# A change to a kernel

A Trainium2 kernel in raw Bass for eight cores. Each change is traced through the code before it is run; then its result is given, and at the end why.

## The inputs

From the reference program:

~~~python
kernel_name = 'mk_hybrid_d1_jaxref_r8_827d92'
~~~

The reference program's inputs, by name, type and shape, before any split over the cores:

~~~text
L0_attn_a_x: float32 [2, 1024, 128]
L0_attn_a_Wq: float32 [128, 128]
L0_attn_a_bq: float32 [128]
L0_attn_a_Wkd: float32 [128, 64]
L0_attn_a_bkd: float32 [64]
L0_attn_a_Wku: float32 [32, 256]
L0_attn_a_bku: float32 [256]
L0_attn_a_Wo: float32 [128, 128]
L0_attn_a_bo: float32 [128]
L0_attn_b_W_q: float32 [128, 128]
L0_attn_b_W_k: float32 [128, 128]
L0_attn_b_W_v: float32 [128, 128]
L0_attn_b_W_o: float32 [128, 128]
L0_attn_b_W_down_kv: float32 [128, 32]
L0_attn_b_W_up_k: float32 [32, 128]
L0_attn_b_W_up_v: float32 [32, 128]
L0_ffn_gate_w: float32 [64, 128]
L0_ffn_gate_bias: float32 [64]
L0_ffn_eg_w: float32 [64, 64, 128]
L0_ffn_eu_w: float32 [64, 64, 128]
L0_ffn_ed_w: float32 [64, 128, 64]
L0_ffn_sg_w: float32 [128, 128]
L0_ffn_su_w: float32 [128, 128]
L0_ffn_sd_w: float32 [128, 128]
~~~

## The kernel

This version passes the check below. Parts that the changes do not touch are left out, as marked.

~~~python
from collections import namedtuple
from contextlib import ExitStack
import concourse.bass as bass
from concourse import mybir
F32 = mybir.dt.float32
BF16 = mybir.dt.bfloat16
F16 = mybir.dt.float16
ALU = mybir.AluOpType
ACT = mybir.ActivationFunctionType
AX = mybir.AxisListType
U32 = mybir.dt.uint32
P = 128
B, T, C, H = 2, 1024, 128, 16
D = C // H
CORES = 8
KT = T // P
OWN = B * KT // CORES
PAIRS_OF_TILES = KT // OWN
HG = 4
NG = H // HG
BANK = 512
E, I, TOPK, GROUPS, TOPG = 64, 64, 6, 8, 4
PAIRS = E // 2
LAT = 32
# ... lines 25 to 27 left out
TERMS = 3
# ... lines 29 to 39 left out
class Phase:
    def __init__(self, nc, whole, scope, label, like=None):
        self.nc, self.whole, self.scope, self.label = nc, whole, scope, label
        self.sems, self.like = {}, like.sems if like else {}
    def sem(self, *names):
        for n in names:
            if n not in self.sems:
                self.sems[n] = self.like[n] if n in self.like else \
                    self.whole.enter_context(self.nc.semaphore(f"{n}_{self.label}"))
        made = [self.sems[n] for n in names]
        return made if len(made) > 1 else made[0]
    def sb(self, name, shape, dt):
        return self.scope.enter_context(self.nc.sbuf_tensor(f"{name}_{self.label}", shape, dt))
def clear_semaphores(sp, phases):
    numbers = sorted({s.num for ph in phases for s in ph.sems.values()})
    first = numbers[0]
    for n, after in zip(numbers, numbers[1:] + [None]):
        if after != n + 1:
            sp.sem_clear(range(first, n + 1))
            first = after
def kernel_program(nc, ins, spread, out):
    with ExitStack() as whole:
        def keep(s, shape, dt):
            return whole.enter_context(nc.sbuf_tensor(s, shape, dt))
        ps = whole.enter_context(nc.psum_tensor("ps", [P, 8 * BANK], F32))
        def bank(i, n=1):
            return ps[:, i * BANK:(i + n) * BANK]
        phases = {}
        def phase(label, scope, like=None):
            phases[label] = Phase(nc, whole, scope, label, phases.get(like))
            return phases[label]
        row = lambda a: a.rearrange("(o n) -> o n", o=1)
        first = {"ident": (ins["ident"], [P, P], F32), "factors": (ins["factors"], [P, 16], F32),
                 "wq": (ins["wq"], [P, NG, P], F32), "qk_bias": (ins["qk_bias"], [P, 4 * NG], F32),
                 "wkd": (ins["wkd"], [P, 2, LROWS], F32), "bkd": (ins["bkd"], [LROWS, 2], F32),
                 "wku": (ins["wku"], [LROWS, NG * P + C], F32),
                 "bv": (row(ins["bv"]).broadcast_to([P, C]), [P, C], F32)}
        later = {"ident_h": (ins["ident_h"], [P, P], F16),
# ... lines 78 to 87 left out
        w = {key: keep(f"w_{key}", shape, dt) for group in (first, later) for key, (_, shape, dt) in group.items()}
        x_tok = keep("x_tok", [P, KT, C], F32)
        v_group = keep("v_group", [P, KT, NG, HG, 32], F32)
        wh = keep("wh", [P, PAIRS + 1, 3 * P], F16)
        wl = keep("wl", [P, PAIRS + 1, 3 * P], F16)
        ident_loaded, first_loaded, later_loaded, second_loaded = (
            whole.enter_context(nc.semaphore(s)) for s in ("ident_loaded", "first_loaded", "later_loaded", "second_loaded"))
        attn_first = keep("attn_tok", [P, KT, NG, HG, D], F32)
        x_halves = keep("x_halves", [P, 2, T], F16)
        xh, xl = x_halves[:, 0, :], x_halves[:, 1, :]
        begun = keep("first_weight_halves", [P, KT // 2, 2, E], F16)
        begun_score = keep("first_weights", [P, KT // 2, E], F32)
        with ExitStack() as layer:
            def lb(s, shape, dt):
                return layer.enter_context(nc.sbuf_tensor(s, shape, dt))
            q_stack = lb("q_stack", [P, 2 * NG, HG, BANK], F16)
            k_stack = lb("k_stack", [P, NG, T], F16)
            with ExitStack() as scope:
                xnT = scope.enter_context(nc.sbuf_tensor("xnT_1", [P, T], F32))
                q_flat = scope.enter_context(nc.sbuf_tensor("q_flat", [P, NG, T], F16))
                with ExitStack() as norm:
                    norm_phase(nc, phase("norm1", norm), x_tok, KT, w, xnT, bank,
# ... lines 110 to 119 stand in the diff
        wu = keep("wu3", [LROWS, 2, WU2], F16)
        latent_w = keep("latent_w", [P, LROWS], F32)
        with ExitStack() as scope:
            moe_phase(nc, phase("moe1", scope), w, x_tok, KT, xh, xl, None, wh, wl, bank,
                      loads=(second_loaded, [(w[k], second[k][0]) for k in second]), made=(wu, latent_w),
                      over=[phases[n] for n in ("norm1", "project1", "attention1")], begun=(begun, begun_score, attn_first, x_own, spread))
        with ExitStack() as layer:
            def lb(s, shape, dt):
                return layer.enter_context(nc.sbuf_tensor(s, shape, dt))
            q_stack = lb("q_stack2", [P, STACKS2, PER2, OWN * P], F16)
            k_stack = lb("k_stack2", [P, STACKS2, KPOS2 * P], F16)
            attn_tok = lb("attn_tok2", [P, OWN, NG, HG, D], F32)
            xnT = attn_first[:, :, :, :, :].rearrange("p t g h d -> p (t g h d)")
            with ExitStack() as norm:
                norm_phase(nc, phase("norm3", norm, "norm1"), x_own, KT, w, xnT, bank)
            with ExitStack() as scope:
                keys = DecayedKeys(nc, w, wu, scope.enter_context(nc.sbuf_tensor("sides3", [LROWS, 2, KPOS2 * P], F16)), k_stack)
                junk = [x_halves[:, :, :].rearrange("p x t -> p (x t)").bitcast(BF16)[:, n * BANK:(n + 1) * BANK]
                        for n in range(4)]
                second_attention(nc, phase("attention2", scope, "attention1"), w, xnT, latent_w, q_stack, keys, v_group,
                                 attn_tok, bank, w["b_wu"][:, :, :].rearrange("p x n -> p (x n)")[:, 0:T], junk,
# ... lines 141 to 148 left out
            with ExitStack() as scope:
                xnT = scope.enter_context(nc.sbuf_tensor("xnT_4", [P, OWN * P], F32))
                norm_phase(nc, phase("norm4", scope), x_own, OWN, w, xnT, bank, halves=(xh, xl, score),
                           attention=(attn_tok, w["b_wo"]), over=[phases["moe1"]])
            with ExitStack() as scope:
                moe_second(nc, phase("moe2", scope, "moe1"), w, x_own, xh, xl, score, wh, wl, bank, out)
LOGITS = 6
def norm_phase(nc, ph, x, tiles, w, xnT, bank, halves=None, attention=None, start=None, over=()):
# ... lines 157 to 166 left out
    (attn_turned, attn_ready, out_ps, added, stat_ready, var_ready, preset, rstd_ready, shift_ready, turned,
     xnT_ready, high_ready, logits_ps) = ph.sem(
        "attn_turned", "attn_ready", "out_ps", "added", "stat_ready", "var_ready", "preset", "rstd_ready",
        "shift_ready", "turned", "xnT_ready", "high_ready", "logits_ps")
    xn_ready = [ph.sem(f"xn_ready{k}") for k in range(chunks)]
    by_dve = range(1 if chunks > 1 else 0, chunks)
    if start:
        x_loaded = [ph.sem(f"x_loaded{k}") for k in range(chunks)]
# ... lines 175 to 182 left out
    with nc.Block() as block:
        if over:
            @block.sync
            def _(sp):
                clear_semaphores(sp, over)
        if start:
            x_in, v_group, q_stack, ident_loaded, first_loaded, first, later_loaded, later = start
            @block.sync
            def _(sp):
                x_tiles = x_in.rearrange("(t p) c -> p t c", p=P)
                for k in range(chunks):
                    sp.dma_start(x[:, part(k), :], x_tiles[:, part(k), :]).then_inc(x_loaded[k], 16)
                for n, (dst, src) in enumerate(first):
                    sp.dma_start(dst.ap(), src).then_inc(first_loaded if n else ident_loaded, 16)
                for dst, src in later:
                    sp.dma_start(dst.ap(), src).then_inc(later_loaded, 16)
        @block.vector
        def _(dve):
            def statistics(k):
                if attention:
                    dve.wait_ge(out_ps, k + 1)
                    rows = x[:, part(k), :].rearrange("p t c -> p (t c)")
                    nc.vector.tensor_tensor(rows, rows, bank(2 + k % 2)[:, 0:width], ALU.add).then_inc(added, 1)
# ... lines 206 to 238 left out
        def _(pool):
            def clear_some(n0, n1):
                for n in range(n0, n1):
                    clear(nc, q_stack[:, n:n + 1, :, :])
# ... lines 243 to 250 left out
            if start:
                nc.gpsimd.memset(v_group[:, :, :, :, D:D + 1], 1.0)
                nc.gpsimd.memset(v_group[:, :, :, :, D + 1:], 0.0)
        @block.tensor
        def _(pe):
            if attention:
                attn_tok, wo = attention
                def turn(k):
                    for t in some(k):
                        last = nc.tensor.transpose(bank(k % 2)[:, columns(t)],
                                                   attn_tok[:, t].rearrange("p g h d -> p (g h d)"), ident[:, :])
# ... lines 262 to 272 left out
            def logits(k):
                pe.wait_ge(xnT_ready, k + 1)
                for t in some(k):
                    last = nc.tensor.matmul(bank(LOGITS + k)[:, t % per * E:(t % per + 1) * E], xnT[:, t * P:(t + 1) * P],
# ... lines 277 to 286 left out
        def _(act):
# ... lines 288 to 299 left out
            for k in range(chunks):
                act.wait_ge(turned, per * (k + 1))
                nc.scalar.activation(xnT[:, chunk(k)], bank(4 + k)[:, 0:width], ACT.Copy).then_inc(xnT_ready, 1)
                if halves:
                    nc.scalar.activation(halves[0][:, chunk(k)], bank(4 + k)[:, 0:width], ACT.Copy, scale=XS)\
                        .then_inc(high_ready, 1)
            if halves:
                for k in range(chunks):
                    act.wait_ge(logits_ps, k + 1)
                    nc.scalar.activation(halves[2][:, part(k), :].rearrange("p t e -> p (t e)"),
                                         bank(LOGITS + k)[:, 0:per * E], ACT.Sigmoid)
MQ1, MK1, MQ2, MK2, CK2, MSIDE, MLAT, MLATW, SEL, UNSEL = 0, 1, 2, 3, 4, 5, 6, 7, 8, 8 + PAIRS_OF_TILES
def clear(nc, stack):
    return nc.gpsimd.memset(stack[:, :, :, :].rearrange("p s h t -> p (s h t)").bitcast(U32), 0)
def project_first(nc, ph, w, xnT, v_group, q_flat, q_stack, k_stack, bank, first):
    chunks = T // BANK
    per = BANK // P
    gelu = ph.sb("gelu", [LROWS, 2, T], F32)
    lat = ph.sb("lat", [LROWS, T], F32)
    lat_high = ph.sb("lat_high", [LROWS, T], F16)
    lat3 = ph.sb("lat3", [LROWS, T], F16)
    wq = ph.sb("wq_scaled", [P, NG, P], F32)
    wku_high = ph.sb("wku_high", [LROWS, NG * P + C], F16)
    wku = ph.sb("wku3", [LROWS, NG * P + C], F16)
    bias = ph.sb("bias_scaled", [P, 4 * NG], F32)
    RING = 4
    taken = ph.sb("high_of_low_rows", [P, RING, BANK], F16)
    (scaled, weight_high, weight_split, gelu_ps, gelu_ready, lat_ready, lat_taken, lat_split, qk_ps, taken_ready,
     stacked, v_ps, placed) = ph.sem(
        "scaled", "weight_high", "weight_split", "gelu_ps", "gelu_ready", "lat_ready", "lat_taken", "lat_split", "qk_ps",
        "taken_ready", "stacked", "v_ps", "placed")
    jobs = [(o, g, k) for o in range(2) for g in range(NG) for k in range(chunks)]
    factors, stacks = w["factors"], (q_flat, k_stack)
    def chunk(k):
        return slice(k * BANK, (k + 1) * BANK)
    with nc.Block() as block:
        @block.sync
        def _(sp):
            for g in range(NG):
                sp.wait_ge(stacked, (g + 1) * chunks)
# ... lines 340 to 346 stand in the diff
            for k in range(chunks):
                for part in range(2):
                    nc.tensor.matmul(bank(2 * k + part)[0:LROWS, :], w["wkd"][:, part, :], xnT[:, chunk(k)],
                                     start=True, stop=True).then_inc(gelu_ps, 1)
            pe.wait_ge(scaled, 2)
            for j, (o, g, k) in enumerate(jobs):
                if j >= RING:
                    pe.wait_ge(stacked, j - RING + 1)
                if o == 0:
                    last = nc.tensor.matmul(bank(4 + j % RING), wq[:, g, :], xnT[:, chunk(k)], start=True, stop=True)
                else:
                    if g == 0 and k == 0:
                        pe.wait_ge(weight_split, 1)
                        pe.wait_ge(lat_split, chunks)
                    last = nc.tensor.matmul(bank(4 + j % RING), wku[:, g * P:(g + 1) * P], lat3[:, chunk(k)],
                                            start=True, stop=True)
                last.then_inc(qk_ps, 1)
            for k in range(chunks):
                for t in range(per * k, per * (k + 1)):
                    last = nc.tensor.matmul(bank(k)[:, t % per * P:(t % per + 1) * P], lat3[:, t * P:(t + 1) * P],
                                            wku[:, NG * P:NG * P + C], start=True, stop=True)
                last.then_inc(v_ps, 1)
        @block.scalar
        def _(act):
# ... lines 371 to 379 left out
            for j, (o, g, k) in enumerate(jobs):
# ... lines 381 to 385 left out
                if j >= RING:
                    act.wait_ge(stacked, j - RING + 1)
                nc.scalar.activation(taken[:, j % RING, :], bank(4 + j % RING), ACT.Identity,
                                     scale=factors[:, (MQ1, MK1)[o]:(MQ1, MK1)[o] + 1],
                                     bias=bias[:, (2 * o + 1) * NG + g:(2 * o + 1) * NG + g + 1])\
                    .then_inc(taken_ready, 1)
        @block.vector
        def _(dve):
# ... lines 394 to 398 left out
            nc.vector.scalar_tensor_tensor(out=wku[:, :], in0=w["wku"][:, :], scalar=LS, in1=wku_high[:, :],
                                           op0=ALU.mult, op1=ALU.subtract).then_inc(weight_split, 1)
            for j, (o, g, k) in enumerate(jobs):
                if j < chunks:
                    dve.wait_ge(gelu_ready, 2 * (j + 1))
                    nc.vector.tensor_tensor(lat[:, chunk(j)], gelu[:, 0, chunk(j)], gelu[:, 1, chunk(j)], ALU.add)\
                        .then_inc(lat_ready, 1)
                elif j < 2 * chunks:
                    i = j - chunks
                    dve.wait_ge(lat_taken, i + 1)
                    nc.vector.scalar_tensor_tensor(out=lat3[:, chunk(i)], in0=lat[:, chunk(i)], scalar=LS,
                                                   in1=lat_high[:, chunk(i)], op0=ALU.mult, op1=ALU.subtract)\
                        .then_inc(lat_split, 1)
                dve.wait_ge(taken_ready, j + 1)
                nc.vector.scalar_tensor_tensor(
                    out=stacks[o][:, g, chunk(k)], in0=bank(4 + j % RING),
                    scalar=bias[:, 2 * o * NG + g:2 * o * NG + g + 1], in1=taken[:, j % RING, :],
                    op0=ALU.add, op1=ALU.subtract).then_inc(stacked, 1)
            for k in range(chunks):
                dve.wait_ge(v_ps, k + 1)
                nc.vector.scalar_tensor_tensor(
                    out=v_group[:, per * k:per * (k + 1), :, :, 0:D].rearrange("p t g h d -> p t (g h) d"),
# ... lines 421 to 426 stand in the diff
        self.nc, self.w, self.wu, self.sides3, self.k_stack = nc, w, wu, sides3, k_stack
        self.pieces = [(k * BANK, BANK) for k in range(T // BANK)] + [(T, OWN * P)]
    def jobs(self, stacks):
        return [(s, c) for c in (0, 2, 1) for s in stacks]
    def piece(self, c):
        return slice(self.pieces[c][0], self.pieces[c][0] + self.pieces[c][1])
    def product(self, dst, s, c):
        for side in range(2):
            last = self.nc.tensor.matmul(dst, self.wu[:, side, s * P:(s + 1) * P], self.sides3[:, side, self.piece(c)],
                                         start=side == 0, stop=side == 1)
        return last
    def take(self, dst, src):
        return self.nc.scalar.activation(dst, src, ACT.Identity, scale=self.w["factors"][:, MK2:MK2 + 1],
                                         bias=self.w["factors"][:, CK2:CK2 + 1])
Back = namedtuple("Back", "pe act dve")
ALIKE = Back(0.2, 0.2, 0.2)
BACK = Back(0.02, 0.2, 0.14)
def mixed_order(todo, steps, s_banks, st_banks, probs, first_units, transfer, lead, chain, after, ahead, sum_banks=2, busy=(0.0, 0.0, 0.0), back=ALIKE):
    free, exps, values, whole = [], [], [], []
    maxima, rows, sums = {}, {}, {}
    (pe, act, dve), pool = busy, 0.0
    done = {}
# ... lines 449 to 452 left out
    while True:
# ... lines 454 to 477 left out
        if given < len(todo):
            item, (_, _, costs, needs) = todo[given][0], todo[given]
            start = max([pe, bank_free() + back.dve] + [done[one] + back.dve for one in needs])
            choices.append((start, dve - start - lead, item))
        if n < len(steps) and n - probs < len(values) and steps[n][0] in rows:
            start = max(pe, exps[-st_banks] + back.act if len(exps) >= st_banks else 0.0, rows[steps[n][0]])
# ... lines 484 to 529 left out
        elif kind == "MT":
# ... lines 531 to 533 left out
            rows[a] = dve + transfer
# ... lines 535 to 559 left out
class CausalBlocks:
    HALF = KT // 2
    def __init__(self, q_stack, k_stack):
        self.q_stack, self.k_stack = q_stack, k_stack
    def blocks(self):
        return [(half, g) for half in range(2) for g in range(NG)]
    def max_row(self, b):
        half, g = self.blocks()[b]
        return self.q_stack[ROWS1:ROWS1 + 1, 2 * g + half, :, :].rearrange("p h t -> p (h t)")
    def units(self, half):
        units = []
        for h in range(HG):
            if half:
                units += [[(h, i, 0, BANK, 0, False)] for i in range(self.HALF)]
            for some in ([3], [0, 2]):
                col, pieces = 0, []
                for i in some:
                    n = (i + 1) * P
                    pieces.append((h, i, half * BANK, n, col, True))
                    col += n
                units.append(pieces)
            if h % 2:
                units.append([(h - 1, 1, half * BANK, 2 * P, 0, True), (h, 1, half * BANK, 2 * P, 2 * P, True)])
        return units
    def steps(self, half):
        h4 = range(HG)
        first = half * self.HALF
# ... lines 587 to 593 stand in the diff
    NB = len(blocks)
    MR = HG * HALF
    scale = D ** -0.5 / QS ** 2
    S_BANKS, ST_BANKS, O_BANK = 3, 3, 6
    PROBS = 4
    JUNK = S_BANKS + ST_BANKS
    prob = ph.sb("prob", [P, PROBS, HG, BANK], F32)
    o_sum = ph.sb("o_sum", [P, 2, BANK], F32)
    half_max = ph.sb("half_max", [P, HG, HALF, 2], F32)
    row_max = ph.sb("row_max", [P, MR], F32)
    max_neg = ph.sb("max_neg", [MR, NB, P], F16)
    inverse = ph.sb("inverse", [P, NB, HALF, HG], F32)
    junk = ph.sb("junk", [P, JUNK, BANK], BF16)
    experts, wh, wl, x_tok, xh, xl, weight_halves, score = aside
    attn = attn_tok
    attnT = ph.sb("attnT", [P, BANK], F32)
    stats = ph.sb("stats", [P, HALF, 6], F32)
    mv = ph.sb("mv", [P, HALF, 2], F32)
    ve = ph.sb("ve", [P, 4, HALF], F32)
    xn = ph.sb("xn", [P, HALF, C], F32)
    xnT = ph.sb("xnT", [P, BANK], F32)
    routing = Routing(nc, ph, w, HALF)
    (biased, stat_ready, var_ready, rstd_ready, shift_ready, xn_ready, xnT_ready, high_ready, power_ready) = ph.sem(
# ... lines 617 to 622 left out
    (slot_full, slot_free, st_full, exp_done, pv_done, o_ready, max_ready, inverse_ready, preset, selected, raw_high,
     raw_times, raw_low) = ph.sem(
        "slot_full", "slot_free", "st_full", "exp_done", "pv_done", "o_ready", "max_ready", "inverse_ready", "preset",
        "selected", "raw_high", "raw_times", "raw_low")
    max_loaded = [ph.sem(f"max_loaded{b}") for b in range(NB)]
    raw_loaded = [ph.sem(f"raw_loaded{b}") for b in range(2)]
    def high_of(k):
        return wh[:, k * BATCH:(k + 1) * BATCH, :].rearrange("p e n -> p (e n)")
    steps = [(b, s, some) for b, (half, g) in enumerate(blocks) for s, some in enumerate(plan.steps(half))]
    NS = len(steps)
    at_step = {(b, s): n for n, (b, s, _) in enumerate(steps)}
    steps_of = [len(plan.steps(half)) for half, g in blocks]
# ... lines 635 to 655 left out
    for b, (half, g) in enumerate(blocks):
        units = plan.units(half)
# ... lines 658 to 662 left out
    for n, (b, s, some) in enumerate(steps):
        width = sum(q1 - q0 for _, _, q0, q1, _ in some[0])
        of_head = width * len(some) // HG
# ... lines 666 to 672 left out
    order = mixed_order(todo, timed, S_BANKS, ST_BANKS, PROBS, len(plan.units(0)), 3.2, 0.5, aside_of_tail, NG - 1, 6, back=BACK)
# ... lines 674 to 685 left out
    with nc.Block() as block:
        @block.sync
        def _(sp):
            def load(k, i):
                if k >= 2:
                    sp.wait_ge(raw_low, BATCH * (k - 2) + i + 1)
                part, pair = slice(i * 3 * P, (i + 1) * 3 * P), k * BATCH + i
                sp.dma_start(raw[:, k % 2, part], experts[:, pair * 3 * P:(pair + 1) * 3 * P]).then_inc(raw_loaded[k % 2], 16)
            for pair in range(2 * BATCH):
                load(*divmod(pair, BATCH))
            for kind, a, u, _ in order:
                if kind == "MT":
                    sp.wait_ge(slot_free, number["MT", a, 0, 0] + 1)
                    sp.dma_start(plan.max_row(a), max_neg[:, a, :]).then_inc(max_loaded[a], 16)
# ... lines 700 to 704 left out
        def _(pe):
            pe.wait_ge(*later)
            for kind, a, u, _ in order:
# ... lines 708 to 712 left out
                if kind == "TA":
                    pe.wait_ge(slot_free, number["ON", NG - 1, 0, 0] + 1)
                    for t in range(HALF):
                        last = nc.tensor.transpose(at[:, t * P:(t + 1) * P], attn[:, t].rearrange("p g h d -> p (g h d)"),
                                                   ident[:, :])
                    last.then_inc(slot_full, 1)
                elif kind == "WO":
                    pe.wait_ge(slot_free, number["TA", 0, 0, 0] + 1)
                    for t in range(HALF):
                        last = nc.tensor.matmul(at[:, t * P:(t + 1) * P], attnT[:, t * P:(t + 1) * P], w["wo"][:, :],
                                                start=True, stop=True)
                    last.then_inc(slot_full, 1)
                elif kind == "TX":
                    pe.wait_ge(xn_ready, HALF)
                    for t in range(HALF):
                        last = nc.tensor.transpose(at[:, t * P:(t + 1) * P], xn[:, t, :], ident[:, :])
                    last.then_inc(slot_full, 1)
                elif kind == "LG":
                    pe.wait_ge(xnT_ready, 1)
                    for t in range(HALF):
                        last = nc.tensor.matmul(at[:, t * E:(t + 1) * E], xnT[:, t * P:(t + 1) * P], w["gate"][:, :],
                                                start=True, stop=True)
                    last.then_inc(slot_full, 1)
                elif kind in ("RS", "NM", "SG", "RT"):
# ... lines 737 to 742 stand in the diff
                    last.then_inc(slot_full, 1)
                elif kind == "MT":
                    pe.wait_ge(max_ready, a + 1)
                    nc.tensor.transpose(at[0:MR, 0:P], row_max[:, :], ident[:, :]).then_inc(slot_full, 1)
                elif kind == "ON":
                    pe.wait_ge(o_ready, a + 1)
                    for q in range(HALF):
                        last = nc.tensor.transpose(at[:, q * P:(q + 1) * P], o_sum[:, a % 2, q * P:(q + 1) * P], ident[:, :])
                    last.then_inc(slot_full, 1)
                elif kind == "ST":
                    b, s, some = steps[a]
                    half, g = blocks[b]
                    if s == 0 and u == 0:
                        pe.wait_ge(max_loaded[b], 16)
                    t = exps_before[a] + u
                    if t >= ST_BANKS:
                        pe.wait_ge(exp_done, t - ST_BANKS + 1)
                    dst = bank(S_BANKS + t % ST_BANKS)
                    for h, j, q0, q1, col in some[u]:
                        last = nc.tensor.matmul(dst[:, col:col + q1 - q0], k_stack[:, g, j * P:(j + 1) * P],
                                                q_stack[:, 2 * g + half, h, q0:q1], start=True, stop=True)
                    last.then_inc(st_full, 1)
                else:
                    b, s, some = steps[a]
                    half, g = blocks[b]
# ... lines 768 to 774 left out
                    for part in parts:
                        for h, i, j, q0, q1, col in part:
                            last = nc.tensor.matmul(
                                bank(O_BANK + b % 2)[32 * h:32 * h + 32, q0:q1], v_group[:, j, g, h, :],
                                prob[:, a % PROBS, i, col:col + q1 - q0], start=j == 0,
                                stop=a in last_step, skip_group_check=True)
                    last.then_inc(pv_done, 1)
        @block.scalar
        def _(act):
            def copy_out(b):
                act.wait_ge(pv_done, last_step[b] + 1)
                if b >= 2:
                    act.wait_ge(slot_full, number["ON", b - 2, 0, 0] + 1)
                nc.scalar.activation(o_sum[:, b % 2, :], bank(O_BANK + b % 2), ACT.Copy).then_inc(o_ready, 1)
            def convert(k):
                act.wait_ge(raw_loaded[k % 2], 16 * BATCH * (k // 2 + 1))
                nc.scalar.activation(raw[:, k % 2, :], raw[:, k % 2, :], ACT.Copy, scale=WS).then_inc(raw_times, 1)
                act.wait_ge(raw_times, k + 1)
                nc.scalar.activation(high_of(k), raw[:, k % 2, :], ACT.Copy).then_inc(raw_high, 1)
            for k in range(BATCHES):
                if CONVERTED_AFTER[k] is None:
                    convert(k)
            for kind, n, i, _ in order:
                if kind == "ST":
# ... lines 799 to 804 stand in the diff
                    nc.scalar.activation(prob[:, n % PROBS, i, 0:width], bank(S_BANKS + t % ST_BANKS)[:, 0:width],
                                         ACT.Exp, scale=scale).then_inc(exp_done, 1)
                    if i == len(some) - 1:
                        for k in range(BATCHES):
                            if CONVERTED_AFTER[k] == n:
                                convert(k)
                elif kind == "PV" and n in last_step:
                    copy_out(steps[n][0])
                elif kind == "SG":
                    act.wait_ge(slot_free, number["LG", 0, 0, 0] + 1)
                    nc.scalar.activation(score[:, :, :], score[:, :, :], ACT.Exp).then_inc(power_ready, 1)
        @block.vector
        def _(dve):
            dve.wait_ge(*later)
            nc.vector.memset(half_max[:, :, :, :], -3e38).then_inc(preset, 1)
            dve.wait_ge(preset, 1)
            turns = 0
            def statistics(n):
                rows = x_tok[:, 0:HALF, :].rearrange("p t c -> p (t c)")
                dve.wait_ge(biased, 1)
                nc.vector.tensor_tensor(rows, rows, slot_bank(n), ALU.add).then_inc(slot_free, 1)
                dve.wait_ge(slot_free, n + 1)
# ... lines 827 to 841 left out
            def split_normed(n):
                nc.vector.tensor_copy(xnT[:, :], slot_bank(n)).then_inc(xnT_ready, 1)
# ... lines 844 to 855 left out
            for kind, b, u, _ in on_dve:
# ... lines 857 to 865 left out
                half, g = blocks[b]
# ... lines 867 to 875 left out
                elif kind == "S":
                    units = plan.units(half)
# ... lines 878 to 897 left out
                else:
                    view = at.rearrange("p (k h m) -> p k h m", k=HALF, h=HG)
# ... lines 900 to 902 left out
                    nc.vector.tensor_tensor(
                        attn[:, half * HALF:(half + 1) * HALF, g, :, :], view[:, :, :, 0:D],
                        inverse[:, b, :, :].rearrange("p k (h o) -> p k h o", o=1).broadcast_to([P, HALF, HG, D]),
# ... lines 906 to 909 left out
        def _(pool):
            def select(n):
                for tile in diagonal(n):
                    pool.wait_ge(exp_done, exps_before[n + 1])
                    nc.gpsimd.affine_select(tile, tile, pattern=[[0, HG], [1, P]], compare_op=ALU.is_ge, fill=0.0,
# ... lines 915 to 920 left out
            pool.wait_ge(*later)
# ... lines 922 to 936 left out
def second_attention(nc, ph, w, xnT, latent_w, q_stack, keys, v_group, attn_tok, bank, raw, junk, own_rows):
# ... lines 938 to 945 left out
    sides3, k_stack, wu, piece = keys.sides3, keys.k_stack, keys.wu, keys.piece
    prob = ph.sb("prob", [P, PROBS, HG, BANK], F32)
    o_sum = ph.sb("o_sum", [P, 2, own], F32)
    half_max = ph.sb("half_max", [P, HG, OWN, 2], F32)
    row_max = ph.sb("row_max", [P, HG * OWN], F32)
    max_neg = ph.sb("max_neg", [HG * OWN, NB, P], F16)
    inverse = ph.sb("inverse", [P, NB, OWN, HG], F32)
    q_flat, value, q_taken, spare = own_rows
# ... lines 954 to 960 left out
    (lat_ps, raw_ready, plain_taken, plain_split, cleared, q_taken_ready, q_stacked, placed, slot_full, slot_free, st_full,
     exp_done, pv_done, o_ready, max_ready, inverse_ready, selected, key_taken_ready) = ph.sem(
        "lat_ps", "raw_ready", "plain_taken", "plain_split", "cleared", "q_taken_ready", "q_stacked", "placed", "slot_full",
        "slot_free", "st_full", "exp_done", "pv_done", "o_ready", "max_ready", "inverse_ready", "selected", "key_taken_ready")
    side_ready, side_taken, side_split = ([ph.sem(f"{n}{c}") for c in range(len(keys.pieces))]
                                          for n in ("side_ready", "side_taken", "side_split"))
    max_loaded = [ph.sem(f"max_loaded{b}") for b in range(NB)]
    def heads(b):
        return [s * PER2 + x for s in blocks[b] for x in range(PER2)]
    def q(h):
        return q_stack[:, h // PER2, h % PER2, :]
    def k(h):
        return k_stack[:, h // PER2, :]
# ... lines 974 to 1001 left out
    def aside(n, act, dve):
# ... lines 1003 to 1008 left out
    todo = queries(blocks[0]) + [aside(0, 1.1, 3.8)] + rows_of(blocks[0], AT_FIRST) + [aside(1, 2.0, 1.2)]
    for b in range(NB):
# ... lines 1011 to 1016 left out
        for u, (y, i, part) in enumerate(some):
            needs = ()
            if y == 0 and i == 0:
                needs = tuple(one[0] for one in (rows_of(blocks[b], LATER) if part else
# ... lines 1021 to 1038 left out
    with nc.Block() as block:
        @block.sync
        def _(sp):
            sp.wait_ge(cleared, 1)
            for kind, a, _, _ in order:
                if kind == "Q" and a in [stacks[-1] for stacks in blocks]:
                    b = [stacks[-1] for stacks in blocks].index(a)
                    first = blocks[b][0]
                    sp.wait_ge(q_stacked, a + 1)
                    for x in range(PER2):
                        rows = slice(PITCH2 * x, PITCH2 * (x + 1))
                        sp.dma_start(q_stack[rows, first:a + 1, x, :], q_flat[rows, first:a + 1, :]).then_inc(placed, 16)
                elif kind == "MT":
                    sp.wait_ge(slot_free, number["MT", a, 0, 0] + 1)
                    sp.dma_start(q_stack[ROWS2:ROWS2 + 1, blocks[a][0]:blocks[a][-1] + 1, :, :]
# ... lines 1054 to 1056 left out
        def _(pe):
            def latents(c):
                nc.tensor.matmul(bank(S_BANKS + c)[0:LROWS, :], latent_w[:, :], xnT[:, c * BANK:(c + 1) * BANK], start=True,
                                 stop=True).then_inc(lat_ps, 1)
            latents(0)
            for item in order:
# ... lines 1063 to 1072 left out
                elif kind == "Q":
                    nc.tensor.matmul(at[:, 0:own], w["b_wq"][:, a, :], xnT[:, 0:own], start=True, stop=True)\
# ... lines 1075 to 1085 left out
                elif kind == "S":
                    y, i, part = units(a)[u]
                    h = heads(a)[y]
                    if u == 0:
                        pe.wait_ge(placed, 16 * PER2 * (a + 1))
                    if y == 0 and i == 0:
                        made = [("K", s, c, 0) for s in blocks[a] for c in ((1,) if part else (0, AGAIN))]
                        pe.wait_ge(slot_free, max(number[one] for one in made) + 1)
# ... lines 1094 to 1097 left out
                elif kind == "MT":
                    rows = len(heads(a)) * OWN
                    pe.wait_ge(max_ready, a + 1)
                    nc.tensor.transpose(at[0:rows, 0:P], row_max[:, 0:rows], ident[:, :]).then_inc(slot_full, 1)
                elif kind == "ON":
                    rows = len(heads(a)) * 32
                    pe.wait_ge(o_ready, a + 1)
                    for t in range(OWN):
                        last = nc.tensor.transpose(at[:, t * P:t * P + rows], o_sum[0:rows, a % 2, t * P:(t + 1) * P],
                                                   ident[0:rows, 0:rows])
# ... lines 1108 to 1121 left out
                else:
# ... lines 1123 to 1130 left out
                    for n, (j, jv, q0, q1, col, _, _) in enumerate(segments[s]):
                        for y, h in enumerate(heads(b)):
                            last = nc.tensor.matmul(
                                accumulator(b)[32 * y:32 * y + 32, q0:q1], v_group[:, jv, h // HG, h % HG, :],
# ... lines 1135 to 1138 left out
        def _(act):
# ... lines 1140 to 1145 left out
            def copy_out(b):
                rows = 32 * len(heads(b))
# ... lines 1148 to 1150 left out
                nc.scalar.activation(o_sum[0:rows, b % 2, :], accumulator(b)[0:rows, :], ACT.Copy).then_inc(o_ready, 1)
# ... lines 1152 to 1191 left out
        def _(dve):
# ... lines 1193 to 1205 left out
            for item in order:
# ... lines 1207 to 1225 left out
                elif kind == "K":
                    job, size = making.index(item), keys.pieces[u][1]
                    dve.wait_ge(key_taken_ready, job + 1)
                    nc.vector.tensor_tensor(k_stack[:, a, piece(u)], at[:, 0:size], key_taken[job % keys.TAKEN][:, 0:size],
                                            ALU.subtract).then_inc(slot_free, 1)
                elif kind == "V":
                    nc.vector.tensor_scalar(
                        v_group[:, per * a:per * (a + 1), :, :, 0:D].rearrange("p t g h d -> p t (g h) d"),
# ... lines 1234 to 1254 left out
                elif kind == "MT":
                    rows = len(heads(a)) * OWN
                    nc.vector.tensor_scalar(max_neg[0:rows, a, :], at[0:rows, 0:P], -1.0 / QS ** 2, None, ALU.mult)\
                        .then_inc(slot_free, 1)
                else:
                    count, first = len(heads(a)), heads(a)[0]
                    view = at[:, 0:own].rearrange("p (k h m) -> p k h m", k=OWN, h=HG)[:, :, 0:count, :]
# ... lines 1262 to 1264 left out
                    nc.vector.tensor_tensor(
                        attn_tok[:, :, :, :, :].rearrange("p t g h d -> p t (g h) d")[:, :, first:first + count, :],
# ... lines 1267 to 1270 left out
        def _(pool):
            clear(nc, q_stack).then_inc(cleared, 1)
            asks = 0
            for kind, n, i, _ in order:
                if kind == "Q":
                    pool.wait_ge(q_taken_ready, asks + 1)
                    nc.gpsimd.tensor_tensor(q_flat[:, n, :], value[:, asks % VALUES, :], q_taken[:, asks % VALUES, :],
# ... lines 1278 to 1295 left out
class Routing:
    SG, SE, BIG = 8 - TOPG, 8 - TOPK, 1e30
    def __init__(self, nc, ph, w, tiles):
# ... lines 1299 to 1306 left out
        self.filled, self.step, self.weights_ready = ph.sem("filled", "step", "weights_ready")
# ... lines 1308 to 1365 left out
def moe_phase(nc, ph, w, x_tok, tiles, xh, xl, score, wh, wl, bank, out=None, loads=None, made=None, over=(), begun=None):
# ... lines 1367 to 1375 left out
    if begun:
        begun_halves, begun_score, attn_tok, x_own, spread = begun
# ... lines 1378 to 1380 left out
        GROUP, GROUPS_AHEAD = 2, 4
        comb_rows = ph.sb("comb_rows", [E, tokens], F32)
        wide = ph.sb("wide", [P, GROUPS_AHEAD, GROUP, width], F32)
        rows_ps, rows_ready, rows_stored = ph.sem("rows_ps", "rows_ready", "rows_stored")
        wide_loaded = [ph.sem(f"wide_loaded{i}") for i in range(GROUPS_AHEAD)]
# ... lines 1386 to 1390 left out
        xnT = ph.sb("xnT", [P, width], F32)
        sums = [attnT, xnT]
        partial = ph.sb("partial", [P, 6, OWN * C], F32)
        (attn_turned, attn_ready, out_ps, summed, stat_ready, var_ready, preset, rstd_ready, shift_ready, xn_ready,
         xn_turned, xnT_ready, high_ready, low_ready, logits_ps, score_ready, moved) = ph.sem(
# ... lines 1396 to 1406 left out
    if loads:
        loaded, some = loads
        wu, latent_w = made
        half = WU2 // 2
        first_layer = w["wku"][:, :].bitcast(F16)
        wu_high = [first_layer[:, 0:half], first_layer[:, half:2 * half],
                   w["wq"][0:LROWS, :, :].rearrange("p g n -> p (g n)").bitcast(F16)[:, 0:half],
                   w["causal"][0:LROWS, :].bitcast(F16)[:, 0:half]]
        kv_turned = ph.sb("kv_turned", [P, C], F32)
        wu_taken, kv_w_ps, kv_w_ready, latent_w_ps = ph.sem("wu_taken", "kv_w_ps", "kv_w_ready", "latent_w_ps")
    (comb_ps, comb_ready, gate_ps, up_ps, weight_ps, silu_done, gated_done,
     hidden_done, high_done, low_done, down_done, y_ready, turned, added, stored) = ph.sem(
# ... lines 1419 to 1459 left out
    with nc.Block() as block:
        @block.sync
        def _(sp):
            if over:
                clear_semaphores(sp, over)
            if loads:
                for dst, src in some:
                    sp.dma_start(dst.ap(), src).then_inc(loaded, 16)
            if loads:
                sp.wait_ge(loaded, 16 * len(some))
            for n, members in enumerate(loads_of):
                p, k = units[members[0]]
                if n == 0 or k != units[loads_of[n - 1][0]][1]:
                    sp.wait_ge(rows_ready, k + 1)
                    sp.dma_start(spread[:, chunk(k)], comb_rows[:, chunk(k)]).then_inc(rows_stored, 16)
                    sp.wait_ge(rows_stored, 16 * (k + 1))
                if n >= GROUPS_AHEAD:
                    sp.wait_ge(hidden_done, loads_of[n - GROUPS_AHEAD][-1] + 1)
                by_side = spread[2 * p:2 * (p + GROUP), chunk(k)].rearrange("(g e) n -> e g n", e=2)
                for e in range(2):
                    rows = by_side[e:e + 1].broadcast_to([I, GROUP, width])
                    sp.dma_start(wide[e * I:(e + 1) * I, n % GROUPS_AHEAD, :, :], rows)\
                        .then_inc(wide_loaded[n % GROUPS_AHEAD], 16)
            if out is not None:
                rows = out.rearrange("(t p) c -> p t c", p=P)
                for k in range(chunks):
                    sp.wait_ge(added, k + 1)
                    sp.dma_start(rows[:, per * k:per * (k + 1), :], x_tok[:, per * k:per * (k + 1), :])\
                        .then_inc(stored, 16)
                sp.wait_ge(stored, 16 * chunks)
        @block.tensor
        def _(pe):
# ... lines 1492 to 1527 left out
            def turn_attention():
                for t in range(per):
                    last = nc.tensor.transpose(behind[:, t * P:(t + 1) * P],
                                               attn_tok[:, per + t].rearrange("p g h d -> p (g h d)"), ident[:, :])
# ... lines 1532 to 1543 left out
            def logits():
                pe.wait_ge(xnT_ready, 1)
                pe.wait_ge(low_ready, 1)
                for t in range(per):
                    last = nc.tensor.matmul(behind[:, t * E:(t + 1) * E], xnT[:, t * P:(t + 1) * P], w["gate"][:, :],
# ... lines 1549 to 1608 left out
        def _(act):
# ... lines 1610 to 1630 left out
            for u, (p, k) in enumerate(units):
# ... lines 1632 to 1638 left out
                if begun and u == TX_AT + 1:
                    act.wait_ge(xn_turned, 1)
                    nc.scalar.activation(xnT[:, :], bank(ACC + 1)[:, 0:width], ACT.Copy).then_inc(xnT_ready, 1)
# ... lines 1642 to 1667 left out
        def _(dve):
            def sum_rows():
                dve.wait_ge(out_ps, 1)
                rows = x_tok[:, per:2 * per, :].rearrange("p t c -> p (t c)")
                nc.vector.tensor_tensor(rows, rows, bank(ACC + 1)[:, 0:width], ALU.add).then_inc(summed, 1)
# ... lines 1673 to 1694 left out
            def move(to, j, factor, to_add=None):
                nonlocal moves
                moves += 1
                rows = x_tok[:, j * OWN:(j + 1) * OWN, :].rearrange("p t c -> p (t c)")
                by = w["factors"][:, factor:factor + 1]
                if to_add is None:
                    made = nc.vector.tensor_scalar(to, rows, by, None, ALU.mult)
                else:
                    made = nc.vector.scalar_tensor_tensor(out=to, in0=rows, scalar=by, in1=to_add, op0=ALU.mult, op1=ALU.add)
# ... lines 1704 to 1762 left out
            def add_sums(k):
                dve.wait_ge(turned, k + 1)
                rows = x_tok[:, per * k:per * (k + 1), :].rearrange("p t c -> p (t c)")
                nc.vector.tensor_tensor(rows, rows, turn_bank("T", k)[:, 0:width], ALU.add).then_inc(added, 1)
# ... lines 1767 to 1817 left out
def moe_second(nc, ph, w, x_own, xh, xl, score, wh, wl, bank, out):
# ... lines 1819 to 1832 left out
    (comb_ps, comb_ready, gate_ps, up_ps, weight_ps, silu_done, up_taken, early_gated, gated_done, hidden_done, high_done,
     low_done, down_done, y_ready, turned, added, stored) = ph.sem(
# ... lines 1835 to 1851 left out
    with nc.Block() as block:
        @block.sync
        def _(sp):
            sp.wait_ge(added, 1)
            sp.dma_start(out.rearrange("(t p) c -> p t c", p=P), x_own[:, 0:tiles, :]).then_inc(stored, 16)
            sp.wait_ge(stored, 16)
# ... lines 1858 to 1925 left out
        def _(dve):
# ... lines 1927 to 1949 left out
            rows = x_own[:, 0:tiles, :].rearrange("p t c -> p (t c)")
            nc.vector.tensor_tensor(rows, rows, bank(GATE)[:, 0:width], ALU.add).then_inc(added, 1)
# ... lines 1952 to 1966 left out
def kernel(**inputs):
# ... lines 1968 to 1977 left out
    def low_rows(kept, heads, pitch, copies):
        one = np.zeros((heads, pitch), np.float32)
        for r in range(copies):
            one[:, r * D:(r + 1) * D] = r % TERMS == kept
        return one.reshape(-1)
# ... lines 1983 to 1986 left out
    shared["wkd"] = np.stack([np.concatenate([wkd[:, half]] * TERMS, 1) for half in (slice(LAT), slice(LAT, None))], 1)
    shared["bkd"] = np.concatenate([bkd.reshape(2, LAT).T] * TERMS)
    shared["wq"] = in_rows(get("L0_attn_a_Wq"), HG, PITCH1, TERMS)
    shared["wku"] = np.concatenate([np.concatenate(
        [in_rows(wku[:, :C], HG, PITCH1, TERMS).reshape(LAT, -1), wku[:, C:]], 1)] * TERMS)
    shared["bv"] = bku[C:]
    def bias_rows(b, kept, top):
        rows = in_rows(b, HG, PITCH1, TERMS)
        rows.reshape(NG, HG, PITCH1)[:, :, ROWS1] = top
        low = np.where(low_rows(kept, HG, PITCH1, TERMS) > 0, rows, np.zeros_like(rows))
        return [rows, low]
# ... lines 1998 to 2002 left out
    def one_side(side):
        rows = in_rows(get("L0_attn_b_W_up_k"), PER2, PITCH2 // 2, TERMS).reshape(LAT, STACKS2, PER2, PITCH2 // 2)
        pad = np.zeros((LAT, STACKS2, PER2, PITCH2), np.float32)
        pad[..., side * TERMS * D:(side + 1) * TERMS * D] = rows[..., :TERMS * D]
# ... lines 2007 to 2027 left out
    def side_rows(before, after):
        one = np.concatenate([np.repeat(before[None], TERMS * D, 0), np.repeat(after[None], TERMS * D, 0),
                              np.zeros((PITCH2 - ROWS2, len(before)))])
        return (QS * np.concatenate([one] * PER2)).astype(np.float32)
    feeds = []
    x = get("L0_attn_a_x")
    for core in range(CORES):
# ... lines 2035 to 2042 left out
        before = np.concatenate([np.full(n, j <= own) for j in places] + [np.zeros(n)])
# ... lines 2044 to 2048 left out
        factors[:, MQ1], factors[:, MK1] = low_rows(1, HG, PITCH1, TERMS), low_rows(2, HG, PITCH1, TERMS)
# ... lines 2050 to 2059 left out
    ins = {key[3:]: nc.dram_tensor(key, a.shape, mybir.dt.from_np(a.dtype), kind="ExternalInput").ap()
           for key, a in feeds[0].items()}
    out = nc.dram_tensor("out_0", (OWN * P, C), F32, kind="ExternalOutput").ap()
    spread = nc.dram_tensor("routing_weights", (E, T), F32, kind="Internal").ap()
# ... lines 2064 to 2066 left out
~~~

## The check

Each version is built for the chip and then run in the instruction-level simulator with its race detector on. The run must end, and the outputs must be finite and agree with the reference within bounds. A version can fail by a data race, a semaphore race, a deadlock, NaN or inf, wrong values, a read of memory that it has not written, or a refusal by the build. The simulator fills memory that was never written with NaN and refuses most reads of bytes that still belong to an earlier tile.

## Change 1, to the kernel above

~~~diff
--- before.py
+++ after.py
@@ -110,10 +110,10 @@
                                start=(ins["x"], v_group, q_stack, ident_loaded, first_loaded,
                                       [(w[k], first[k][0]) for k in first], later_loaded,
                                       [(w[k], later[k][0]) for k in later]))
-                project_first(nc, phase("project1", scope), w, xnT, v_group, q_flat, q_stack, k_stack, bank,
+                placed = project_first(nc, phase("project1", scope), w, xnT, v_group, q_flat, q_stack, k_stack, bank,
                               (first_loaded, 16 * (len(first) - 1)))
             with ExitStack() as scope:
-                causal_attention(nc, phase("attention1", scope), w, q_stack, k_stack, v_group, attn_first, bank,
+                causal_attention(nc, phase("attention1", scope), w, q_stack, k_stack, v_group, attn_first, bank, placed,
                                  (later_loaded, 16 * len(later)), (ins["experts"], wh, wl, x_tok, xh, xl, begun, begun_score))
         w |= {key: keep(f"w_{key}", shape, dt) for key, (_, shape, dt) in second.items()}
         x_own = keep("x_own", [P, KT, C], F32)
@@ -340,7 +340,6 @@
                 for h in range(HG):
                     rows = slice(PITCH1 * h, PITCH1 * (h + 1))
                     sp.dma_start(q_stack[rows, 2 * g:2 * g + 2, h, :], q_flat[rows, g, :]).then_inc(placed, 16)
-            sp.wait_ge(placed, 16 * NG * HG)
         @block.tensor
         def _(pe):
             pe.wait_ge(*first)
@@ -421,6 +420,7 @@
                     in0=bank(k).rearrange("p (t h d) -> p t h d", t=per, h=H), scalar=1.0 / LS ** 2,
                     in1=w["bv"][:, :].rearrange("p (o h d) -> p o h d", o=1, h=H).broadcast_to([P, per, H, D]),
                     op0=ALU.mult, op1=ALU.add)
+    return placed
 class DecayedKeys:
     TAKEN = 3
     def __init__(self, nc, w, wu, sides3, k_stack):
@@ -587,7 +587,7 @@
         before = [[[(h, j, 0, BANK, 0)] for h in h4] for j in range(first + 1)]
         return before + [[[(h, first + 1, P, BANK, 0), (h, first + 3, 3 * P, BANK, 3 * P)] for h in h4],
                          [[(h + x, first + 2, 2 * P, BANK, 2 * P * x) for x in range(2)] for h in h4[::2]]]
-def causal_attention(nc, ph, w, q_stack, k_stack, v_group, attn_tok, bank, later, aside):
+def causal_attention(nc, ph, w, q_stack, k_stack, v_group, attn_tok, bank, placed, later, aside):
     ident = w["ident"]
     plan = CausalBlocks(q_stack, k_stack)
     blocks, HALF = plan.blocks(), plan.HALF
@@ -737,6 +737,8 @@
                     pass
                 elif kind == "S":
                     half, g = blocks[a]
+                    if u == 0 and half == 0:
+                        pe.wait_ge(placed, 16 * HG * (g + 1))
                     for h, i, k0, width, col, _ in plan.units(half)[u]:
                         last = nc.tensor.matmul(at[:, col:col + width], q_stack[:, 2 * g + half, h, i * P:(i + 1) * P],
                                                 k_stack[:, g, k0:k0 + width], start=True, stop=True)
@@ -799,6 +801,8 @@
                     _, _, some = steps[n]
                     width = sum(q1 - q0 for _, _, q0, q1, _ in some[i])
                     t = exps_before[n] + i
+                    if n == 0 and i == 0:
+                        act.wait_ge(placed, 16 * NG * HG)
                     if n >= PROBS and i == 0:
                         act.wait_ge(pv_done, n - PROBS + 1)
                     act.wait_ge(st_full, t + 1)
~~~

### Trace

1. Hunks, in order.
 - `kernel_program`: `placed = project_first(...)`, then passed to `causal_attention`.
 - `project_first`, sync: `sp.wait_ge(placed, 16 * NG * HG)` is removed.
 - `project_first`, end: `return placed`.
 - `causal_attention` signature: new parameter `placed` between `bank` and `later`.
 - PE, kind "S": at `u == 0 and half == 0`, `pe.wait_ge(placed, 16 * HG * (g + 1))` before reads of `q_stack`.
 - ACT, kind "ST": at `n == 0 and i == 0`, `act.wait_ge(placed, 16 * NG * HG)` before the first Exp into `prob`.

2. Python plumbing. The call ends `attn_first, bank, placed, (later_loaded, ...), (ins["experts"], ...)`, and the signature ends `attn_tok, bank, placed, later, aside`. Positions agree. `placed` comes from `ph.sem` in `project_first`. The name list of `causal_attention` has no "placed", so nothing printed rebinds it. This closes.

3. Counts. H = 16 and HG = 4 give NG = 4. The loop issues four DMAs for each g, each adding 16: 64 per group and 256 in all. PE asks for 64, 128, 192 and 256 for g = 0..3. ACT asks for 256. All values are reachable, and SP issues without any wait on the attention phase, so neither wait can hang on its amount.

4. Does the final removed wait still protect `q_flat`? Its scope closes before `causal_attention` allocates. In that earlier scope `xnT_1` takes 1024 * 4 = 4096 bytes per partition, then `q_flat` takes 4 * 1024 * 2 = 8192. The first printed buffer of the new phase is `prob`, 4 * 4 * 512 * 4 = 32768 bytes per partition, so with reuse from the same base it covers bytes 4096 to 12287. Exp is the first writer of `prob`, and the new ACT wait for 256 precedes it. Since 256 is every increment, all sixteen reads of `q_flat` have ended by then. Pool's `affine_select` waits `exp_done`. That hazard closes at `act.wait_ge(placed, 16 * NG * HG)`; the declaration of `raw` is left out.

5. Do the partial PE waits name particular DMAs? SP runs `sp.wait_ge(stacked, (g + 1) * chunks)` with chunks = 2, so thresholds 2, 4, 6 and 8, then four `dma_start` calls per g. `stacked` is incremented by DVE in `project_first`. Nothing in that loop waits for an earlier group's completion or for anything PE does in attention. Groups 1, 2 and 3 can therefore be outstanding when PE waits for 64.

6. First trip: g = 0, wait 64. The intended increments are the four DMAs of g = 0. Suppose one engine's part of the h = 3 transfer for g = 0 is late, while transfers of g = 1 post increments from other engines. The sum can reach 64 with g = 0 incomplete. The Trainium skill's DMA page says data completion is not FIFO per issuing queue, and that with two DMAs in flight sharing one semaphore a threshold for the earlier can be filled by the later one's engines. One queue does not cure this.

7. Middle trip: g = 1, wait 128. Increments of g = 2 and g = 3 can fill it likewise. Last trip: g = 3, wait 256, which takes all sixteen DMAs and is sound. Two of the four PE waits, those for g = 0 and g = 1, are thus ambiguous.

8. Could the boundary between the blocks hide this? Even if every engine meets there, SP has only issued the sixteen DMAs; the deleted line was its printed completion wait. `pe.wait_ge(*later)` waits on `later_loaded`, whose loads were issued before these copies, so it says nothing about `placed`. The ACT wait for 256 does not gate PE's first S, which precedes that block's ST through `max_loaded`.

9. What follows from an early pass: the S matmul reads `q_stack[:, 2 * g + half, h, ...]` possibly before the copy lands. The max row DMA into `q_stack[ROWS1:ROWS1 + 1, ...]` also depends on these waits for its order after placement. Both are data consequences of the same ambiguous count.

10. The clear: `clear_semaphores(sp, over)` in `moe_phase` includes project1. ACT's wait for 256 takes every increment before attention finishes, and both new waits belong to the earlier phase. The block exit is not printed, but no additional increment is left over at this clear.

11. `second_attention` has a similar wait, `16 * PER2 * (a + 1)`, where the Q jobs feeding later DMAs pass through PE's order. Whether that order separates its groups depends on lines left out. It does not supply an order for the sixteen DMAs here, which have no dependence on PE's waits.

12. Forecast: counts and `q_flat` reuse hold, and no deadlock is visible. The certain structural fault is `pe.wait_ge(placed, 16 * HG * (g + 1))` for g = 0 and 1, which increments of later groups can satisfy. Stale reads are only possible on some schedules; the ambiguous wait exists on all of them, so a semaphore race is expected first.

Verdict before the run: it fails with a semaphore race (chance of passing: 15 in 100).

### Result

The version failed with a semaphore race.

~~~text
SemaphoreRace: PE (I-454) waits for semaphore $133 placed_project1 >= 64, which can be met by SP (I-178) (incremented it to 16), SP (I-179) (incremented it to 32), SP (I-180) (incremented it to 48), SP (I-181) (incremented it to 64) and also by SP (I-193) (incremented it to 208), SP (I-194) (incremented it to 224), SP (I-195) (incremented it to 240), SP (I-196) (incremented it to 256): on hardware the wait may pass after either.
~~~

## Trying a fix

Steps 5 and 6 found this: `PE (I-454)` is the g = 0 wait for 64 on `placed_project1`; I-178 to I-181 are the copies of group 0, and I-193 to I-196, reaching 256, those of group 3. Each group's issue must follow completion of the group before.

~~~diff
--- before.py
+++ after.py
@@ -338,4 +338,6 @@
             for g in range(NG):
                 sp.wait_ge(stacked, (g + 1) * chunks)
+                if g:
+                    sp.wait_ge(placed, 16 * HG * g)
                 for h in range(HG):
                     rows = slice(PITCH1 * h, PITCH1 * (h + 1))
~~~

SP now waits for 64, 128 and 192 before issuing groups 1, 2 and 3, so later increments are ordered after those that PE counts. Only group 3 may outlast the block; ACT's 256 still covers it. No semaphore is added and each wait asks only for copies already issued, so no deadlock arises. The remaining risk is a hidden overlap: the left-out declaration of `raw` might reuse `q_flat` before ACT's wait. Chance of passing: 85 in 100.

The patched version passed the check.

The pass confirms that partial counts on `placed` are sound once SP waits for 64, 128 and 192; it was not run on a chip. The patch cures the fault, with more order than needed: it gives up the overlap of different groups' copies, keeping only group 3's completion out of SP's waits. "must follow completion" is too strong: a semaphore per group, waited to 64, would also tie each wait to its copies.

## Why change 1 failed

The deciding rule comes from the Trainium skill's DMA page: completion is not FIFO per queue, and with several DMAs in flight on one semaphore a later one's increments can fill an earlier one's threshold. Before the change, `sp.wait_ge(placed, 16 * NG * HG)` took all 256, a total that only all sixteen copies can give.

A chip could be harmed: PE could pass early and read `q_stack` rows whose copy has not landed. Such a stale read was not run.

The trace in hindsight. Steps 5 and 6 decided it, and both hold. The message confirms the wait at 64. Step 7's same doubt about g = 1 is not named by the message, though the same rule covers it.

In the patched version SP waits out groups 0, 1 and 2 before it issues group 3, so only group 3's reads of `q_flat` can outlast SP's part of the block. The pass therefore supports step 4's reuse argument in the simulator for that group alone. Step 4 left `raw` open, whose declaration is left out, and step 10 the block exit, which is not printed.

To carry over. When one full-total wait on a DMA semaphore is split into per-group waits, check whether later groups' DMAs can be in flight at each partial threshold. If so, give each group its own semaphore, waited to that group's full total, or issue each group only after the earlier groups' full count has been waited for, or only after the partial wait itself has passed.
